# A change to a kernel

A Trainium2 kernel in raw Bass. Each change is traced through the code before it is run; then its result is given, and at the end why.

## The inputs

From the reference program:

~~~python
kernel_name = 'mk_sandwich_d1_jaxref_r4_669de5'
~~~

The reference program's inputs, by name, type and shape:

~~~text
L0_attn_x: float32 [1, 4096, 256]
L0_attn_w_qkv: float32 [256, 768]
L0_attn_b_qkv: float32 [768]
L0_attn_w_proj: float32 [256, 256]
L0_attn_b_proj: float32 [256]
L0_ffn_q_proj_w: float32 [128, 256]
L0_ffn_router_w: float32 [48, 128]
L0_ffn_aux_keys: float32 [1024, 128]
L0_ffn_aux_values: float32 [1024, 256]
L0_ffn_reliability_mask: float32 [1024]
L0_ffn_unc_w1: float32 [64, 256]
L0_ffn_unc_b1: float32 [64]
L0_ffn_unc_w2: float32 [1, 64]
L0_ffn_unc_b2: float32 [1]
L0_ffn_gate_w1: float32 []
L0_ffn_gate_bias: float32 []
~~~

## The kernel

This version passes the check below. Parts that the changes do not touch are left out, as marked.

~~~python
from contextlib import ExitStack
import concourse.bass as bass
from concourse import mybir
F32 = mybir.dt.float32
BF16 = mybir.dt.bfloat16
ALU = mybir.AluOpType
ACT = mybir.ActivationFunctionType
AX = mybir.AxisListType
P = 128
CH = 512
EPS = 1e-5
NB = 3
SLOT_Q = [0, 0, 1, 0, 1, 2]
SLOT_K = [0, 1, 0, 2, 1, 0]
TAKEN = -3.0e38
def sandwich_kernel(nc, x, w_qkv, b_qkv, w_proj, b_proj, q_proj_w, router_w, aux_keys, aux_values,
                    reliability_mask, unc_w1, unc_b1, unc_w2, unc_b2, gate_w1, gate_bias, out):
    _, T, C = x.shape
    H = 16
    D = C // H
    NT = T // P
    NC = T // CH
    TPC = CH // P
    CC = C // P
    BOT = q_proj_w.shape[0]
    RD = router_w.shape[0]
    N = aux_keys.shape[0]
    NV = N // P
    F1 = unc_w1.shape[0]
    SCALE = float(D) ** -0.5
    RSQ = float(RD) ** -0.5
    ROWS = 6 * D
    MROWS = 3
    KG = NT // 2
    AHEAD = 2
    PAIRS = NC // 2
    ITS = H * PAIRS
    LEAD = 6
    W3_LOADS = 14
    MASKROW = 64
    assert ROWS == 96 and C == 256 and T == 4096 and BOT == P and RD <= MASKROW and N == 1024
    x_t = x[0].rearrange("(t p) c -> p t c", p=P)
    out_t = out[0].rearrange("(t p) c -> p t c", p=P)
    parts_dram = nc.dram_tensor("qk_parts", (2, 3, C, T), BF16, kind="Internal").ap()
    with ExitStack() as ctx:
        def sb(name, shape, dt=F32):
            return ctx.enter_context(nc.sbuf_tensor(name, shape, dt))
        def sem(name):
            return ctx.enter_context(nc.semaphore(name))
        ps = ctx.enter_context(nc.psum_tensor("ps", [P, 8, CH], F32))
        x_sb = sb("x_sb", [P, NT, C])
        v_all = sb("v_all", [P, NT * C])
        attn = sb("attn", [P, NC * TPC * C + 8 * D])
        work = sb("work", [P, 8192])
        q_raw = sb("q_raw", [P, NB * T // 2])
        k_raw = sb("k_raw", [P, NB * T // 2])
        v_head = sb("v_head", [P, NB, NT, 32])
        o_sb = sb("o_sb", [P, CH])
        ident = sb("ident", [P, P])
        ident_bf = sb("ident_bf", [P, P], BF16)
        sel = sb("sel", [P, 2 * (D + 1)])
# ... lines 62 to 70 left out
        nm_parts = sb("nm_parts", [P, TPC, MROWS], BF16)
        rinv = sb("rinv", [P, TPC, 2])
        lead = sb("lead", [P, 1])
        q_stack = q_raw[:, :].bitcast(BF16).rearrange("p (b t) -> p b t", b=NB)
        k_stack = k_raw[:, :].bitcast(BF16).rearrange("p (b t) -> p b t", b=NB)
        v_rows = v_all[:, :].rearrange("p (t c) -> p t c", c=C)
        xn = work[:, 0:1024].rearrange("p (t c) -> p t c", t=TPC)
        wqkv = work[:, 2048:3584].rearrange("p (k n) -> p k n", k=CC)
        qk_f32 = k_raw[:, 0:4 * CH].rearrange("p (g t) -> p g t", g=4)
        qk_rest = k_raw[:, 4 * CH:8 * CH].rearrange("p (g t) -> p g t", g=4)
        qk_part = q_raw[:, 0:6 * CH].bitcast(BF16).rearrange("p (g r t) -> p g r t", g=4, r=3)
        bv = work[:, 3584:4096].rearrange("p (a c) -> p a c", a=2)
        bqk = work[:, 4096:4100]
        xnT = attn[:, 0:NC * CC * CH].rearrange("p (c k t) -> p c k t", c=NC, k=CC)
        v_src = [work[:, 1024 * b:1024 * (b + 1)].rearrange("p (k t) -> p k t", k=CC) for b in range(2)]
        probs = work[:, :].rearrange("p (r j t) -> p r j t", r=4, j=4)
        v_head_flat = v_head[:, :, :, :].rearrange("p b t d -> p (b t d)")
        stage_a = v_head_flat[:, 1024:2048].rearrange("p (t c) -> p t c", t=TPC)
        aT = v_head_flat[:, 2048:3072].rearrange("p (k t) -> p k t", k=CC)
        stage_h = work[:, 3072:4096].rearrange("p (t c) -> p t c", t=TPC)
        hT = work[:, 4096:5120].rearrange("p (k t) -> p k t", k=CC)
        queryT = work[:, 5120:5632]
# ... lines 93 to 98 left out
        picked = [v.rearrange("p (a n) -> p a n", a=2) for v in picked_flat]
        wts = [v.rearrange("p (a n) -> p a n", a=2) for v in wts_flat]
        sc_bank = [4, 6]
        values = k_raw[:, 2048:4096].rearrange("p (v c) -> p v c", v=NV)
        rkT = k_raw[:, 4096:5120]
        wproj = k_raw[:, 5120:5632].rearrange("p (k n) -> p k n", k=CC)
        bproj = k_raw[:, 5632:6144].rearrange("p (a c) -> p a c", a=2)
        keys = q_raw[:, 2048:3072].rearrange("p (v c) -> p v c", v=NV)
        keysT = q_raw[:, 3072:4096]
        qpw = q_raw[:, 4096:4352]
        qpT = q_raw[:, 4352:4608].rearrange("p (k n) -> p k n", k=CC)
        routw = q_raw[:, 4608:4736]
        routT = q_raw[:, 4736:4736 + RD]
        u1w = q_raw[:, 4800:5056]
        u1T = q_raw[:, 5056:5184].rearrange("p (k n) -> p k n", k=CC)
        ones = q_raw[:, 5184:5312]
        small = q_raw[:, 5312:5376]
        u1b, u2w, u2b, gw, gb = (small[:, i:i + 1] for i in range(5))
        lvs, lvm, lvr = (small[:, i:i + 1] for i in range(5, 8))
        nbias, wsum, wrec = (small[:, i:i + TPC] for i in range(8, 8 + 3 * TPC, TPC))
        lv, learned, gate, gtmp = (q_raw[:, i:i + NT] for i in range(5376, 5376 + 4 * NT, NT))
        top8 = q_raw[:, 5504:5536].rearrange("p (i e) -> p i e", i=TPC)
        o_mv = q_raw[:, 5536:5568].rearrange("p (b t s) -> p b t s", b=4, s=2)
        o_rstd, o_nmean, o_shift = (q_raw[:, i:i + 16].rearrange("p (b t) -> p b t", b=4) for i in range(5568, 5616, 16))
        wT = q_raw[:, 0:1024].rearrange("p (v t) -> p v t", v=NV)
        wT2 = q_raw[:, 0:1024].rearrange("p (a n) -> p a n", a=2)
        attn_h = attn[:, 8 * D:].rearrange("p (h t d) -> p h t d", h=H, t=NT)
        def agg_tile(n):
            return attn_h[:, :, bass.ds(n, 1), :].rearrange("p h a d -> p (h a) d")
# ... lines 128 to 131 left out
        consts = sem("consts")
# ... lines 133 to 139 left out
        xnT_ready = sem("xnT_ready")
        qk_ready = sem("qk_ready")
        f_ready = sem("f_ready")
        split_own = sem("split_own")
        two_parts = sem("two_parts")
        split_done = sem("split_done")
        parts_out = [sem(f"parts_out{g}") for g in range(4)]
        vsrc_ready = sem("vsrc_ready")
# ... lines 148 to 150 left out
        stack_in = [sem(f"stack_in{b}") for b in range(NB)]
        s_ready = sem("s_ready")
        exp_done = sem("exp_done")
# ... lines 154 to 157 left out
        vhead_ready = sem("vhead_ready")
        pv_done = sem("pv_done")
# ... lines 160 to 166 left out
        pool_passed = sem("pool_passed")
        pe_passed = sem("pe_passed")
# ... lines 169 to 176 left out
        aT_ready = sem("aT_ready")
# ... lines 178 to 216 left out
        CREDIT = {exp_done: 2, max_used: 2, pv_done: 4, o_evac: 1, comb_used: 1, nmparts_ready: 1, negmax_ready: 1,
# ... lines 218 to 223 left out
        def _(sp):
            for c in range(NC):
                sp.dma_start(x_sb[:, TPC * c:TPC * (c + 1), :], x_t[:, TPC * c:TPC * (c + 1), :]).then_inc(x_in[min(c, 2)], 16)
            with sp.Fori(0, NC) as c:
                for g in range(4):
                    sp.wait_ge(split_done, c * 4 + (g + 1 + CREDIT[split_done]))
                    dst = parts_dram[g // 2, :, (g % 2) * P:(g % 2 + 1) * P, bass.ds(c * CH, CH)]
                    sp.dma_start(dst.rearrange("r f t -> f r t"), qk_part[:, g, :, :]).then_inc(parts_out[g], 16)
            for g in range(4):
                sp.wait_ge(parts_out[g], 16 * (NC + 1))
            def load_stack(h, b):
                for s in range(6):
                    for stack, qk, part in ((k_stack, 1, SLOT_K[s]), (q_stack, 0, SLOT_Q[s])):
                        sp.dma_start(stack[D * s:D * (s + 1), b, 0:T], parts_dram[qk, part, bass.ds(h * D, D), :]
                                     ).then_inc(stack_in[b], 16)
            for b in range(NB):
                load_stack(b, b)
            with sp.Fori(1, H // NB) as r:
                for b in range(NB):
                    sp.wait_ge(pv_done, r * (NB * PAIRS * KG) + ((b - 2) * PAIRS * KG + CREDIT[pv_done]))
                    load_stack(r * NB + b, b)
            sp.wait_ge(pv_done, (H - 3) * PAIRS * KG + CREDIT[pv_done])
            load_stack(H - 1, (H - 1) % NB)
            sp.wait_ge(pv_done, (ITS - PAIRS) * KG + CREDIT[pv_done])
            sp.wait_ge(w3_init, 2)
            for dst, src in (
                (wproj, w_proj.rearrange("(k p) n -> p k n", p=P)),
# ... lines 251 to 272 left out
        def _(pool):
# ... lines 274 to 291 left out
            def powers(n, own, rs):
                pool.sem_inc(pool_passed, 1)
                pool.tensor_scalar(veps[:, 0:TPC], mv[:, 0:TPC, 1], EPS, None, ALU.add).then_inc(own, 1)
                pool.wait_ge(own, n)
                pool.tensor_tensor(rstd[:, 0:TPC], veps[:, 0:TPC], minus_half[:, 0:TPC], ALU.pow).then_inc(rs, 1)
            def x_powers(c):
                pool.wait_ge(st_done, c + 1)
                powers(c + 1, rstd_own, rstd_done)
            def third_part(c, g):
                pool.wait_ge(two_parts, c * 4 + (g + 1))
                pool.tensor_tensor(qk_part[:, g, 2, :], qk_rest[:, g, :], qk_part[:, g, 1, :],
                                   ALU.subtract).then_inc(split_done, 1)
            x_powers(0)
            x_powers(1)
            with pool.Fori(0, NC - 2) as c:
                third_part(c, 0)
                third_part(c, 1)
                x_powers(c + 2)
                third_part(c, 2)
                third_part(c, 3)
            with pool.Fori(NC - 2, NC) as c:
                for g in range(4):
                    third_part(c, g)
            pool.memset(sel[:], 0.0).then_inc(consts, 1)
            pool.memset(o_sb[:], 1.0).then_inc(consts, 1)
            pool.memset(v_head[:], 0.0).then_inc(consts, 1)
            pool.wait_ge(consts, 7)
            pool.memset(k_stack[ROWS:ROWS + MROWS, :, :], 1.0).then_inc(consts, 1)
            pool.wait_ge(consts, 8)
            pool.memset(v_head[:, :, :, D], 1.0).then_inc(consts, 1)
            pool.wait_ge(consts, 9)
            for j in range(4):
                half = sel[:, (j // 2) * (D + 1):(j // 2 + 1) * (D + 1)]
                pool.affine_select(out=half, in_=half, compare_op=ALU.not_equal, fill=1.0, base=-32 * j,
                                   pattern=[[-1, D + 1]], channel_multiplier=1).then_inc(consts, 1)
                pool.wait_ge(consts, 10 + j)
            def copy_v(h, b):
                pool.tensor_copy(v_head[:, b, :, 0:D], v_rows[:, :, bass.ds(h * D, D)]).then_inc(vhead_ready, 1)
            with pool.Fori(0, NC) as c:
                for j in range(2):
                    pool.wait_ge(v_evac, c * 2 + (j + 1 + CREDIT[v_evac]))
                    pair = v_rows[:, bass.ds(c * TPC + 2 * j, 2), :]
                    pool.tensor_tensor(pair, pair, bv, ALU.add).then_inc(v_biased, 1)
            pool.wait_ge(v_biased, 2 * NC)
            copy_v(0, 0)
            def split_max(mi):
                pool.wait_ge(negmax_ready, mi + 1 + CREDIT[negmax_ready])
                pool.wait_ge(mrow_ready, mi + CREDIT[mrow_ready])
                pool.sem_inc(pool_passed, 1)
                pool.tensor_copy(nm_parts[:, :, 0], negmax[:, :]).then_inc(pool_own, 1)
                pool.wait_ge(pool_own, mi * 4 + 1)
                pool.tensor_tensor(nm_rest[:, 0, :], negmax[:, :], nm_parts[:, :, 0], ALU.subtract).then_inc(pool_own, 1)
                pool.wait_ge(pool_own, mi * 4 + 2)
                pool.sem_inc(pool_passed, 1)
                pool.tensor_copy(nm_parts[:, :, 1], nm_rest[:, 0, :]).then_inc(pool_own, 1)
                pool.wait_ge(pool_own, mi * 4 + 3)
                pool.tensor_tensor(nm_rest[:, 1, :], nm_rest[:, 0, :], nm_parts[:, :, 1], ALU.subtract).then_inc(pool_own, 1)
                pool.wait_ge(pool_own, mi * 4 + 4)
                pool.sem_inc(pool_passed, 1)
                pool.tensor_copy(nm_parts[:, :, 2], nm_rest[:, 1, :]).then_inc(nmparts_ready, 1)
            with pool.Fori(0, AHEAD) as c:
                split_max(c)
            with pool.Fori(0, H // NB) as r:
                for b in range(NB):
                    pool.wait_ge(pv_done, r * (NB * PAIRS * KG) + (b * PAIRS * KG + CREDIT[pv_done]))
                    pool.sem_inc(pool_passed, 1)
                    copy_v(r * NB + (b + 1), (b + 1) % NB)
                    with pool.Fori(0, NC) as c:
                        split_max(r * (NB * NC) + c + (b * NC + AHEAD))
            pool.wait_ge(pv_done, (ITS - PAIRS) * KG + CREDIT[pv_done])
            pool.memset(rkT, 0.0).then_inc(w3_init, 1)
            pool.memset(ones, 1.0).then_inc(w3_init, 1)
            with pool.Fori(H * NC - NC + AHEAD, H * NC) as c:
                split_max(c)
# ... lines 366 to 372 left out
            def block_powers(c):
                for k in range(2):
                    pool.wait_ge(var_ready, c * 2 + (k + 1))
                    powers(c * 2 + (k + 1), pow_own, rs_ready)
# ... lines 377 to 415 left out
        def _(act):
            act.wait_ge(primed, 1)
            act.activation(lead[:, :], ident[:, 0:1], ACT.Copy)
            def move_xnT(c):
                act.wait_ge(t_ready, c + 1)
                act.activation(xnT[:, bass.ds(c, 1), :, :].rearrange("p a k t -> p (a k) t"), ps[:, 0:2, :],
                               ACT.Copy).then_inc(xnT_ready, 1)
            def evacuate_qk(c, g):
                act.wait_ge(qk_ready, c * 4 + (g + 1))
                act.wait_ge(split_done, c * 4 + (g + 1))
                act.wait_ge(parts_out[g], c * 16 + 16)
                act.activation(qk_f32[:, g, :], ps[:, 2 + g, :], ACT.Identity,
                               bias=bqk[:, g:g + 1]).then_inc(f_ready, 1)
                act.activation(qk_part[:, g, 0, :], ps[:, 2 + g, :], ACT.Identity,
                               bias=bqk[:, g:g + 1]).then_inc(f_ready, 1)
            move_xnT(0)
            act.wait_ge(w_in, 48)
# ... lines 433 to 439 left out
            def copy_xnT(c, b):
                act.wait_ge(v_ready, c * 2 + (CREDIT[v_ready] - 2))
                act.activation(v_src[b], xnT[:, bass.ds(c, 1), :, :].rearrange("p a k t -> p (a k) t"),
                               ACT.Copy).then_inc(vsrc_ready, 1)
            def evacuate_v(c):
                for j in range(2):
                    act.wait_ge(v_ready, c * 2 + (j + 1 + CREDIT[v_ready]))
                    act.activation(v_rows[:, bass.ds(c * TPC + 2 * j, 2), :],
                                   ps[:, 4 + j, :].rearrange("p (a c) -> p a c", a=2), ACT.Copy).then_inc(v_evac, 1)
# ... lines 449 to 455 left out
            evacuate_v(NC - 1)
            def move_max_row(b, c, n):
                act.wait_ge(mrow_ready, n + 1 + CREDIT[mrow_ready])
                act.activation(q_stack[ROWS:ROWS + MROWS, b, bass.ds(c * CH, CH)], ps[0:MROWS, 7, :],
                               ACT.Copy).then_inc(mrow_done, 1)
            def exponential(g, i, it):
                if i == 0:
                    act.wait_ge(pv_done, it * KG + (g + 1))
                act.wait_ge(s_ready, it * (4 * KG) + (4 * g + i + 1))
                act.activation(probs[:, g % 4, i, :], ps[:, 4 + i % 2, :], ACT.Exp, scale=SCALE).then_inc(exp_done, 1)
            def move_aT(c):
                act.wait_ge(aT_psum, c + 1 + CREDIT[aT_psum])
                act.wait_ge(y_psum, c * 2 + CREDIT[y_psum])
                act.activation(aT, ps[:, 0:2, :], ACT.Copy).then_inc(aT_ready, 1)
            def attend(it, next_row, move_after={}):
                for g in range(KG):
                    for i in range(4):
                        if g in (8, KG - 1) and i == 2 and next_row:
                            odd = g // (KG - 1)
                            move_max_row(next_row[0], next_row[1] + odd, it * 2 + (2 + odd))
                        if g or i >= 2:
                            exponential(g, i, it)
                    if g in move_after:
                        move_aT(move_after[g])
                if next_row:
                    exponential(0, 0, it + 1)
                    exponential(0, 1, it + 1)
                act.wait_ge(pv_done, it * KG + (KG + CREDIT[pv_done]))
                act.wait_ge(comb_ready, it + 1)
                act.activation(o_sb[:, :], ps[:, 6, :], ACT.Copy).then_inc(o_evac, 1)
            move_max_row(0, 0, 0)
            move_max_row(0, 1, 1)
            exponential(0, 0, 0)
            exponential(0, 1, 0)
            with act.Fori(0, H // NB) as r:
                for b in range(NB):
                    first = r * (NB * PAIRS) + b * PAIRS
                    with act.Fori(0, PAIRS - 1) as j:
                        attend(first + j, (b, j * 2 + 2))
                    attend(first + (PAIRS - 1), ((b + 1) % NB, 0))
            with act.Fori(0, PAIRS - 1) as j:
                attend(j + (H - 1) * PAIRS, (0, j * 2 + 2))
            attend(ITS - 1, None, {5: 0, 12: 1})
            def move_wT(c, i):
                n = c * TPC + i
                act.wait_ge(wT_psum, n + 1 + CREDIT[wT_psum])
                act.wait_ge(agg_psum, n + CREDIT[agg_psum])
                act.activation(wT2, ps[:, 0:2, :], ACT.Copy).then_inc(wT_ready, 1)
            def exponentials(c, i):
                n = c * TPC + i
# ... lines 506 to 509 left out
            def stage_block(c):
                act.wait_ge(h_ready, c + 1)
                act.wait_ge(hT_psum, c + CREDIT[hT_psum])
                act.activation(stage_h, v_rows[:, bass.ds(c * TPC, TPC), :], ACT.Copy).then_inc(stage_h_ready, 1)
# ... lines 514 to 549 left out
        def _(dve):
# ... lines 551 to 560 left out
            def x_tile(c, i):
                return x_sb[:, bass.ds(c * TPC + i, 1), :].rearrange("p a c -> p (a c)")
            def x_stats(c):
                tile_stats(lambda i: x_tile(c, i), c, st_own).then_inc(st_done, 1)
            def norm_chunk(c):
                dve.wait_ge(rstd_done, c + 1)
                for i in range(TPC):
                    dve.tensor_scalar(xn[:, i, :], x_tile(c, i), mv[:, i, 0:1], rstd[:, i:i + 1],
                                      ALU.subtract, ALU.mult).then_inc(xn_ready, 1)
            def split(c, g):
                f, rest, part = qk_f32[:, g, :], qk_rest[:, g, :], qk_part[:, g, :, :]
                dve.wait_ge(f_ready, c * 8 + (2 * (g + 1) + CREDIT[f_ready]))
                dve.tensor_tensor(rest, f, part[:, 0, :], ALU.subtract).then_inc(split_own, 1)
                dve.wait_ge(split_own, c * 4 + (g + 1))
                dve.tensor_copy(part[:, 1, :], rest).then_inc(two_parts, 1)
            dve.wait_ge(x_in[0], 16)
            x_stats(0)
            dve.wait_ge(primed, 1)
# ... lines 579 to 620 left out
            def h_tile(c, i):
                return v_rows[:, bass.ds(c * TPC + i, 1), :].rearrange("p a c -> p (a c)")
            def project_out(c):
                for j in range(2):
                    dve.wait_ge(y_psum, c * 2 + (j + 1 + CREDIT[y_psum]))
                    dve.tensor_tensor(v_rows[:, bass.ds(c * TPC + 2 * j, 2), :], ps[:, 2 + j, :].rearrange("p (a c) -> p a c", a=2),
                                      bproj, ALU.add).then_inc(y_evac, 1)
            def projected_stats(c):
                dve.wait_ge(y_evac, c * 2 + (2 + CREDIT[y_evac]))
                tile_stats(lambda i: h_tile(c, i), c * 7, y_own).then_inc(var_ready, 1)
# ... lines 631 to 639 left out
            def block_stats(c):
                dve.wait_ge(y_own, c * 7 + 3)
                tile_stats(lambda i: x_tile(c, i), c * 7 + 3, y_own).then_inc(var_ready, 1)
# ... lines 643 to 735 left out
            def step(sem_, n, ins):
                ins.then_inc(sem_, 1)
                dve.wait_ge(sem_, n)
# ... lines 739 to 779 left out
        def _(pe):
# ... lines 781 to 793 left out
            def xnT_block(c, k):
                return xnT[:, bass.ds(c, 1), k, :].rearrange("p a t -> p (a t)")
            def project_v(c, b, j):
                pe.wait_ge(vsrc_ready, c + 1)
                pe.wait_ge(v_evac, c * 2 + (j + 1))
                for a in range(2):
                    i = 2 * j + a
                    for k in range(CC):
                        last = pe.matmul(ps[:, 4 + j, C * a:C * (a + 1)], v_src[b][:, k, P * i:P * (i + 1)],
                                         wqkv[:, k, 2 * C:3 * C], start=(k == 0), stop=(k == CC - 1))
                last.then_inc(v_ready, 1)
# ... lines 805 to 821 left out
            def max_pair(k, mi, b1, c):
                pe.wait_ge(max_used, mi * 16 + (k + 1))
                for e in range(2):
                    last = pe.matmul(ps[:, 2 * (k % 2) + e, :], q_stack[0:ROWS, b1, bass.ds(c * CH + (k // 4) * P, P)],
                                     k_stack[0:ROWS, b1, CH * (2 * (k % 4) + e):CH * (2 * (k % 4) + e + 1)],
                                     start=True, stop=True)
                last.then_inc(m_ready, 1)
            def score(g, i, it, b, j):
                pe.wait_ge(exp_done, it * (4 * KG) + (4 * g + i + 1))
                tile = 2 * g + i % 2
                pe.matmul(ps[:, 4 + i % 2, :], k_stack[0:ROWS + MROWS, b, P * tile:P * (tile + 1)],
                          q_stack[0:ROWS + MROWS, b, bass.ds(j * (2 * CH) + (i // 2) * CH, CH)],
                          start=True, stop=True).then_inc(s_ready, 1)
            def weighted_values(g, it, b):
                pe.wait_ge(exp_done, it * (4 * KG) + (4 * g + 4 + CREDIT[exp_done]))
                if g == 0:
                    pe.wait_ge(o_evac, it + 1)
                for i in range(4):
                    last = pe.matmul(ps[32 * i:32 * i + 32, 6, :], v_head[:, b, 2 * g + i % 2, :], probs[:, g % 4, i, :],
                                     start=(g == 0), stop=(g == KG - 1))
                last.then_inc(pv_done, 1)
            def combine(it):
                pe.wait_ge(o_evac, it + 1)
                pe.wait_ge(comb_used, it + 1)
                for i in range(TPC):
                    last = pe.matmul(ps[:, 7, 64 * i:64 * i + 2 * (D + 1)], o_sb[:, P * i:P * (i + 1)], sel[:, :],
                                     start=True, stop=True)
                last.then_inc(comb_ready, 1)
            def max_row(n, combined):
                pe.wait_ge(nmparts_ready, n + 1 + CREDIT[nmparts_ready])
                pe.wait_ge(mrow_done, n + CREDIT[mrow_done])
                pe.wait_ge(comb_used, combined + CREDIT[comb_used])
                for i in range(TPC):
                    last = pe.matmul(ps[0:MROWS, 7, P * i:P * (i + 1)], nm_parts[:, i, :], ident_bf[:, :],
                                     start=True, stop=True)
                last.then_inc(mrow_ready, 1)
            def first_scores(it, b, j):
                pe.wait_ge(mrow_done, it * 2 + (1 + CREDIT[mrow_done]))
                score(0, 0, it, b, j)
                score(0, 1, it, b, j)
            def attend(it, b, j, ahead, following, extra={}):
                for g in range(KG):
                    if g:
                        score(g, 0, it, b, j)
                        score(g, 1, it, b, j)
                        weighted_values(g - 1, it, b)
                    else:
                        pe.wait_ge(mrow_done, it * 2 + (2 + CREDIT[mrow_done]))
                    score(g, 2, it, b, j)
                    score(g, 3, it, b, j)
                    for p in (LEAD + 2 * g, LEAD + 2 * g + 1):
                        if p // 16 < len(ahead):
                            max_pair(p % 16, it * 2 + (AHEAD + p // 16), *ahead[p // 16])
                    if g == 1:
                        combine(it)
                    if g in (7, KG - 2) and following:
                        max_row(it * 2 + (AHEAD + g // (KG - 2)), it + 1)
                    if g in extra:
                        extra[g]()
                if following:
                    first_scores(it + 1, *following)
                weighted_values(KG - 1, it, b)
            pe.wait_ge(stack_in[0], 16 * 12)
            with pe.Fori(0, AHEAD) as c:
                for k in range(16):
                    max_pair(k, c, 0, c)
                    if k % 4 == 1:
                        project_v(c * 2 + (NC // 2 + k // 8), k // 8, k // 4 % 2)
            max_row(0, 0)
            for k in range(LEAD):
                max_pair(k, AHEAD, 0, AHEAD)
            max_row(1, 0)
            pe.wait_ge(vhead_ready, 1)
            first_scores(0, 0, 0)
            with pe.Fori(0, H // NB) as r:
                for b in range(NB):
                    first = r * (NB * PAIRS) + b * PAIRS
                    b1 = (b + 1) % NB
                    pe.wait_ge(vhead_ready, r * NB + (b + 1))
                    pe.sem_inc(pe_passed, 1)
                    with pe.Fori(0, PAIRS - 2) as j:
                        attend(first + j, b, j, [(b, j * 2 + c) for c in (2, 3, 4)], (b, j + 1))
                    pe.wait_ge(stack_in[b1], (r + 1 + (b + 1) // NB) * (16 * 12))
                    attend(first + (PAIRS - 2), b, PAIRS - 2, [(b, NC - 2), (b, NC - 1), (b1, 0)], (b, PAIRS - 1))
                    attend(first + (PAIRS - 1), b, PAIRS - 1, [(b1, 0), (b1, 1), (b1, 2)], (b1, 0))
            def transpose_weights():
                pe.wait_ge(w3_in, 16 * W3_LOADS)
                pe.wait_ge(max_used, H * NC * 16 + CREDIT[max_used])
                for v in range(NV):
                    pe.transpose(ps[:, v // 4, P * (v % 4):P * (v % 4 + 1)], keys[:, v, :], ident[:, :])
                for k in range(CC):
                    pe.transpose(ps[:, 2, P * k:P * (k + 1)], qpw[:, P * k:P * (k + 1)], ident[:, :])
                    pe.transpose(ps[:, 2, 3 * P + F1 * k:3 * P + F1 * (k + 1)], u1w[0:F1, P * k:P * (k + 1)],
                                 ident[0:F1, 0:F1])
                pe.transpose(ps[:, 2, 2 * P:2 * P + RD], routw[0:RD, :], ident[0:RD, 0:RD]).then_inc(w3_t, 1)
            def route_keys():
                pe.wait_ge(w3_e, 4)
# ... lines 919 to 921 left out
            def attn_transpose(c):
                pe.wait_ge(stage_a_ready, c + 1)
                transpose_chunk(stage_a, aT_psum)
            def project_out(c, j):
                pe.wait_ge(aT_ready, c + 1)
                pe.wait_ge(y_evac, c * 2 + (j + 1))
                for a in range(2):
                    i = 2 * j + a
                    for k in range(CC):
                        last = pe.matmul(ps[:, 2 + j, C * a:C * (a + 1)], aT[:, k, P * i:P * (i + 1)], wproj[:, k, :],
                                         start=(k == 0), stop=(k == CC - 1))
                last.then_inc(y_psum, 1)
            def first_transpose():
                pe.wait_ge(w3_e, 6)
                attn_transpose(0)
            first = (H - 1) * PAIRS
            pe.wait_ge(vhead_ready, H)
            with pe.Fori(0, PAIRS - 2) as j:
                attend(j + first, 0, j, [(0, j * 2 + c) for c in (2, 3, 4)], (0, j + 1))
            attend(ITS - 2, 0, PAIRS - 2, [(0, NC - 2), (0, NC - 1)], (0, PAIRS - 1))
            attend(ITS - 1, 0, PAIRS - 1, [], None,
                   {1: transpose_weights, 3: route_keys, 5: first_transpose, 7: lambda: project_out(0, 0),
# ... lines 944 to 1011 left out
INPUTS = ["L0_attn_x", "L0_attn_w_qkv", "L0_attn_b_qkv", "L0_attn_w_proj", "L0_attn_b_proj", "L0_ffn_q_proj_w",
          "L0_ffn_router_w", "L0_ffn_aux_keys", "L0_ffn_aux_values", "L0_ffn_reliability_mask", "L0_ffn_unc_w1",
          "L0_ffn_unc_b1", "L0_ffn_unc_w2", "L0_ffn_unc_b2", "L0_ffn_gate_w1", "L0_ffn_gate_bias"]
def kernel(**inputs):
# ... lines 1016 to 1020 left out
    for name in INPUTS:
        a = np.ascontiguousarray(inputs[name])
        arrays[name] = a
        args.append(nc.dram_tensor(name, a.shape, mybir.dt.from_np(a.dtype), kind="ExternalInput").ap())
    shape = arrays["L0_attn_x"].shape
    args.append(nc.dram_tensor("out", shape, F32, kind="ExternalOutput").ap())
# ... lines 1027 to 1030 left out
~~~

## The check

Each version is built for the chip and then run in the instruction-level simulator with its race detector on. The run must end, and the outputs must be finite and agree with the reference within bounds. A version can fail by a data race, a semaphore race, a deadlock, NaN or inf, wrong values, a read of memory that it has not written, or a refusal by the build. The simulator fills memory that was never written with NaN and refuses most reads of bytes that still belong to an earlier tile. The race detector takes semaphore waits and drains, with what follows from them, as order. Queue order serves between TensorE's matmuls and transposes, except in the row-tile case below; on another engine it does not order a compute instruction's write after an earlier compute instruction's read, whatever the distance. It also counts as data races, when nothing orders them, two engines on one PSUM bank and 32-partition quadrant, reads included; two matmuls from different row tiles of one tiling mode into one bank and quadrant; and two Pool instructions in which different Q7 cores both read or both write the same 16 partitions, the cores being counted from each operand's start partition. A wait on an engine's compute instruction covers its earlier compute instructions. Most reads of SBUF or PSUM bytes last written under another tensor's name are refused, padding included.

## Change 1, to the kernel above

~~~diff
--- before.py
+++ after.py
@@ -3,15 +3,18 @@
 from concourse import mybir
 F32 = mybir.dt.float32
 BF16 = mybir.dt.bfloat16
+F32R = mybir.dt.float32r
 ALU = mybir.AluOpType
 ACT = mybir.ActivationFunctionType
 AX = mybir.AxisListType
 P = 128
 CH = 512
 EPS = 1e-5
-NB = 3
-SLOT_Q = [0, 0, 1, 0, 1, 2]
-SLOT_K = [0, 1, 0, 2, 1, 0]
+NB = 2
+HALF = 64
+SLOT_ROW = [0, 16, 48, 64, 80, 96]
+SLOT_Q = [0, 0, 1, 0, 0, 1]
+SLOT_K = [0, 1, 0, 0, 1, 0]
 TAKEN = -3.0e38
 def sandwich_kernel(nc, x, w_qkv, b_qkv, w_proj, b_proj, q_proj_w, router_w, aux_keys, aux_values,
                     reliability_mask, unc_w1, unc_b1, unc_w2, unc_b2, gate_w1, gate_bias, out):
@@ -29,8 +32,10 @@
     F1 = unc_w1.shape[0]
     SCALE = float(D) ** -0.5
     RSQ = float(RD) ** -0.5
-    ROWS = 6 * D
+    ROWS = 3 * D
+    MROW = 2 * D
     MROWS = 3
+    LOADS = 2 * len(SLOT_ROW)
     KG = NT // 2
     AHEAD = 2
     PAIRS = NC // 2
@@ -38,10 +43,10 @@
     LEAD = 6
     W3_LOADS = 14
     MASKROW = 64
-    assert ROWS == 96 and C == 256 and T == 4096 and BOT == P and RD <= MASKROW and N == 1024
+    assert D == 16 and H % NB == 0 and C == 256 and T == 4096 and BOT == P and RD <= MASKROW and N == 1024
     x_t = x[0].rearrange("(t p) c -> p t c", p=P)
     out_t = out[0].rearrange("(t p) c -> p t c", p=P)
-    parts_dram = nc.dram_tensor("qk_parts", (2, 3, C, T), BF16, kind="Internal").ap()
+    parts_dram = nc.dram_tensor("qk_parts", (2, 2, C, T), F32, kind="Internal").ap()
     with ExitStack() as ctx:
         def sb(name, shape, dt=F32):
             return ctx.enter_context(nc.sbuf_tensor(name, shape, dt))
@@ -51,10 +56,17 @@
         x_sb = sb("x_sb", [P, NT, C])
         v_all = sb("v_all", [P, NT * C])
         attn = sb("attn", [P, NC * TPC * C + 8 * D])
-        work = sb("work", [P, 8192])
-        q_raw = sb("q_raw", [P, NB * T // 2])
-        k_raw = sb("k_raw", [P, NB * T // 2])
+        work = sb("work", [P, 6656])
+        q_at = nc.sbuf_base
+        q_stack = sb("q_stack", [P, NB, T], F32R)
+        k_at = nc.sbuf_base
+        k_stack = sb("k_stack", [P, NB, T], F32R)
+        q_raw = nc.alloc_sbuf_tensor_at("q_raw", [P, NB * T], F32, offset=q_at)
+        k_raw = nc.alloc_sbuf_tensor_at("k_raw", [P, NB * T], F32, offset=k_at)
+        qk_part = nc.alloc_sbuf_tensor_at("qk_part", [P, 4, 2, CH], F32R, offset=q_at)
+        qk_high = nc.alloc_sbuf_tensor_at("qk_high", [P, 4, 2, CH], F32, offset=q_at)
         v_head = sb("v_head", [P, NB, NT, 32])
+        aT = sb("aT", [P, CC, CH])
         o_sb = sb("o_sb", [P, CH])
         ident = sb("ident", [P, P])
         ident_bf = sb("ident_bf", [P, P], BF16)
@@ -71,22 +83,17 @@
         nm_parts = sb("nm_parts", [P, TPC, MROWS], BF16)
         rinv = sb("rinv", [P, TPC, 2])
         lead = sb("lead", [P, 1])
-        q_stack = q_raw[:, :].bitcast(BF16).rearrange("p (b t) -> p b t", b=NB)
-        k_stack = k_raw[:, :].bitcast(BF16).rearrange("p (b t) -> p b t", b=NB)
         v_rows = v_all[:, :].rearrange("p (t c) -> p t c", c=C)
         xn = work[:, 0:1024].rearrange("p (t c) -> p t c", t=TPC)
         wqkv = work[:, 2048:3584].rearrange("p (k n) -> p k n", k=CC)
         qk_f32 = k_raw[:, 0:4 * CH].rearrange("p (g t) -> p g t", g=4)
-        qk_rest = k_raw[:, 4 * CH:8 * CH].rearrange("p (g t) -> p g t", g=4)
-        qk_part = q_raw[:, 0:6 * CH].bitcast(BF16).rearrange("p (g r t) -> p g r t", g=4, r=3)
         bv = work[:, 3584:4096].rearrange("p (a c) -> p a c", a=2)
         bqk = work[:, 4096:4100]
         xnT = attn[:, 0:NC * CC * CH].rearrange("p (c k t) -> p c k t", c=NC, k=CC)
         v_src = [work[:, 1024 * b:1024 * (b + 1)].rearrange("p (k t) -> p k t", k=CC) for b in range(2)]
-        probs = work[:, :].rearrange("p (r j t) -> p r j t", r=4, j=4)
+        probs = work[:, 0:2 * 4 * CH].rearrange("p (r j t) -> p r j t", r=2, j=4)
         v_head_flat = v_head[:, :, :, :].rearrange("p b t d -> p (b t d)")
         stage_a = v_head_flat[:, 1024:2048].rearrange("p (t c) -> p t c", t=TPC)
-        aT = v_head_flat[:, 2048:3072].rearrange("p (k t) -> p k t", k=CC)
         stage_h = work[:, 3072:4096].rearrange("p (t c) -> p t c", t=TPC)
         hT = work[:, 4096:5120].rearrange("p (k t) -> p k t", k=CC)
         queryT = work[:, 5120:5632]
@@ -99,27 +106,27 @@
         picked = [v.rearrange("p (a n) -> p a n", a=2) for v in picked_flat]
         wts = [v.rearrange("p (a n) -> p a n", a=2) for v in wts_flat]
         sc_bank = [4, 6]
-        values = k_raw[:, 2048:4096].rearrange("p (v c) -> p v c", v=NV)
-        rkT = k_raw[:, 4096:5120]
-        wproj = k_raw[:, 5120:5632].rearrange("p (k n) -> p k n", k=CC)
-        bproj = k_raw[:, 5632:6144].rearrange("p (a c) -> p a c", a=2)
-        keys = q_raw[:, 2048:3072].rearrange("p (v c) -> p v c", v=NV)
-        keysT = q_raw[:, 3072:4096]
-        qpw = q_raw[:, 4096:4352]
-        qpT = q_raw[:, 4352:4608].rearrange("p (k n) -> p k n", k=CC)
-        routw = q_raw[:, 4608:4736]
-        routT = q_raw[:, 4736:4736 + RD]
-        u1w = q_raw[:, 4800:5056]
-        u1T = q_raw[:, 5056:5184].rearrange("p (k n) -> p k n", k=CC)
-        ones = q_raw[:, 5184:5312]
-        small = q_raw[:, 5312:5376]
+        values = k_raw[:, 4096:6144].rearrange("p (v c) -> p v c", v=NV)
+        rkT = k_raw[:, 6144:7168]
+        wproj = k_raw[:, 7168:7680].rearrange("p (k n) -> p k n", k=CC)
+        bproj = k_raw[:, 7680:8192].rearrange("p (a c) -> p a c", a=2)
+        keys = q_raw[:, 4096:5120].rearrange("p (v c) -> p v c", v=NV)
+        keysT = q_raw[:, 5120:6144]
+        qpw = q_raw[:, 6144:6400]
+        qpT = q_raw[:, 6400:6656].rearrange("p (k n) -> p k n", k=CC)
+        routw = q_raw[:, 6656:6784]
+        routT = q_raw[:, 6784:6784 + RD]
+        u1w = q_raw[:, 6848:7104]
+        u1T = q_raw[:, 7104:7232].rearrange("p (k n) -> p k n", k=CC)
+        ones = q_raw[:, 7232:7360]
+        small = q_raw[:, 7360:7424]
         u1b, u2w, u2b, gw, gb = (small[:, i:i + 1] for i in range(5))
         lvs, lvm, lvr = (small[:, i:i + 1] for i in range(5, 8))
         nbias, wsum, wrec = (small[:, i:i + TPC] for i in range(8, 8 + 3 * TPC, TPC))
-        lv, learned, gate, gtmp = (q_raw[:, i:i + NT] for i in range(5376, 5376 + 4 * NT, NT))
-        top8 = q_raw[:, 5504:5536].rearrange("p (i e) -> p i e", i=TPC)
-        o_mv = q_raw[:, 5536:5568].rearrange("p (b t s) -> p b t s", b=4, s=2)
-        o_rstd, o_nmean, o_shift = (q_raw[:, i:i + 16].rearrange("p (b t) -> p b t", b=4) for i in range(5568, 5616, 16))
+        lv, learned, gate, gtmp = (q_raw[:, i:i + NT] for i in range(7424, 7424 + 4 * NT, NT))
+        top8 = q_raw[:, 7552:7584].rearrange("p (i e) -> p i e", i=TPC)
+        o_mv = q_raw[:, 7584:7616].rearrange("p (b t s) -> p b t s", b=4, s=2)
+        o_rstd, o_nmean, o_shift = (q_raw[:, i:i + 16].rearrange("p (b t) -> p b t", b=4) for i in range(7616, 7664, 16))
         wT = q_raw[:, 0:1024].rearrange("p (v t) -> p v t", v=NV)
         wT2 = q_raw[:, 0:1024].rearrange("p (a n) -> p a n", a=2)
         attn_h = attn[:, 8 * D:].rearrange("p (h t d) -> p h t d", h=H, t=NT)
@@ -140,8 +147,7 @@
         xnT_ready = sem("xnT_ready")
         qk_ready = sem("qk_ready")
         f_ready = sem("f_ready")
-        split_own = sem("split_own")
-        two_parts = sem("two_parts")
+        rows_set = sem("rows_set")
         split_done = sem("split_done")
         parts_out = [sem(f"parts_out{g}") for g in range(4)]
         vsrc_ready = sem("vsrc_ready")
@@ -228,22 +234,20 @@
                 for g in range(4):
                     sp.wait_ge(split_done, c * 4 + (g + 1 + CREDIT[split_done]))
                     dst = parts_dram[g // 2, :, (g % 2) * P:(g % 2 + 1) * P, bass.ds(c * CH, CH)]
-                    sp.dma_start(dst.rearrange("r f t -> f r t"), qk_part[:, g, :, :]).then_inc(parts_out[g], 16)
+                    sp.dma_start(dst.rearrange("r f t -> f r t"), qk_high[:, g, :, :]).then_inc(parts_out[g], 16)
             for g in range(4):
                 sp.wait_ge(parts_out[g], 16 * (NC + 1))
             def load_stack(h, b):
-                for s in range(6):
-                    for stack, qk, part in ((k_stack, 1, SLOT_K[s]), (q_stack, 0, SLOT_Q[s])):
-                        sp.dma_start(stack[D * s:D * (s + 1), b, 0:T], parts_dram[qk, part, bass.ds(h * D, D), :]
+                for row, pq, pk in zip(SLOT_ROW, SLOT_Q, SLOT_K):
+                    for stack, qk, part in ((k_stack, 1, pk), (q_stack, 0, pq)):
+                        sp.dma_start(stack[row:row + D, b, 0:T].bitcast(F32), parts_dram[qk, part, bass.ds(h * D, D), :]
                                      ).then_inc(stack_in[b], 16)
-            for b in range(NB):
-                load_stack(b, b)
+            load_stack(0, 1)
+            load_stack(1, 0)
             with sp.Fori(1, H // NB) as r:
-                for b in range(NB):
-                    sp.wait_ge(pv_done, r * (NB * PAIRS * KG) + ((b - 2) * PAIRS * KG + CREDIT[pv_done]))
-                    load_stack(r * NB + b, b)
-            sp.wait_ge(pv_done, (H - 3) * PAIRS * KG + CREDIT[pv_done])
-            load_stack(H - 1, (H - 1) % NB)
+                for u in range(NB):
+                    sp.wait_ge(pv_done, r * (NB * PAIRS * KG) + ((u - 1) * PAIRS * KG + CREDIT[pv_done]))
+                    load_stack(r * NB + u, 1 - u)
             sp.wait_ge(pv_done, (ITS - PAIRS) * KG + CREDIT[pv_done])
             sp.wait_ge(w3_init, 2)
             for dst, src in (
@@ -297,34 +301,26 @@
             def x_powers(c):
                 pool.wait_ge(st_done, c + 1)
                 powers(c + 1, rstd_own, rstd_done)
-            def third_part(c, g):
-                pool.wait_ge(two_parts, c * 4 + (g + 1))
-                pool.tensor_tensor(qk_part[:, g, 2, :], qk_rest[:, g, :], qk_part[:, g, 1, :],
-                                   ALU.subtract).then_inc(split_done, 1)
-            x_powers(0)
-            x_powers(1)
-            with pool.Fori(0, NC - 2) as c:
-                third_part(c, 0)
-                third_part(c, 1)
-                x_powers(c + 2)
-                third_part(c, 2)
-                third_part(c, 3)
-            with pool.Fori(NC - 2, NC) as c:
-                for g in range(4):
-                    third_part(c, g)
+            with pool.Fori(0, NC) as c:
+                x_powers(c)
             pool.memset(sel[:], 0.0).then_inc(consts, 1)
             pool.memset(o_sb[:], 1.0).then_inc(consts, 1)
             pool.memset(v_head[:], 0.0).then_inc(consts, 1)
             pool.wait_ge(consts, 7)
-            pool.memset(k_stack[ROWS:ROWS + MROWS, :, :], 1.0).then_inc(consts, 1)
+            pool.memset(v_head[:, :, :, D], 1.0).then_inc(consts, 1)
             pool.wait_ge(consts, 8)
-            pool.memset(v_head[:, :, :, D], 1.0).then_inc(consts, 1)
-            pool.wait_ge(consts, 9)
             for j in range(4):
                 half = sel[:, (j // 2) * (D + 1):(j // 2 + 1) * (D + 1)]
                 pool.affine_select(out=half, in_=half, compare_op=ALU.not_equal, fill=1.0, base=-32 * j,
                                    pattern=[[-1, D + 1]], channel_multiplier=1).then_inc(consts, 1)
-                pool.wait_ge(consts, 10 + j)
+                pool.wait_ge(consts, 9 + j)
+            pool.wait_ge(split_done, 4 * NC + CREDIT[split_done])
+            pool.memset(k_stack[MROW:MROW + D, :, :].bitcast(F32), 0.0).then_inc(rows_set, 1)
+            for g in range(4):
+                pool.wait_ge(parts_out[g], 16 * (NC + 1))
+            pool.memset(q_stack[MROW:MROW + D, :, :].bitcast(F32), 0.0).then_inc(rows_set, 1)
+            pool.wait_ge(rows_set, 2)
+            pool.memset(k_stack[MROW:MROW + MROWS, :, :].bitcast(F32), 1.0).then_inc(rows_set, 1)
             def copy_v(h, b):
                 pool.tensor_copy(v_head[:, b, :, 0:D], v_rows[:, :, bass.ds(h * D, D)]).then_inc(vhead_ready, 1)
             with pool.Fori(0, NC) as c:
@@ -333,7 +329,7 @@
                     pair = v_rows[:, bass.ds(c * TPC + 2 * j, 2), :]
                     pool.tensor_tensor(pair, pair, bv, ALU.add).then_inc(v_biased, 1)
             pool.wait_ge(v_biased, 2 * NC)
-            copy_v(0, 0)
+            copy_v(0, 1)
             def split_max(mi):
                 pool.wait_ge(negmax_ready, mi + 1 + CREDIT[negmax_ready])
                 pool.wait_ge(mrow_ready, mi + CREDIT[mrow_ready])
@@ -351,13 +347,16 @@
                 pool.tensor_copy(nm_parts[:, :, 2], nm_rest[:, 1, :]).then_inc(nmparts_ready, 1)
             with pool.Fori(0, AHEAD) as c:
                 split_max(c)
-            with pool.Fori(0, H // NB) as r:
-                for b in range(NB):
-                    pool.wait_ge(pv_done, r * (NB * PAIRS * KG) + (b * PAIRS * KG + CREDIT[pv_done]))
-                    pool.sem_inc(pool_passed, 1)
-                    copy_v(r * NB + (b + 1), (b + 1) % NB)
-                    with pool.Fori(0, NC) as c:
-                        split_max(r * (NB * NC) + c + (b * NC + AHEAD))
+            def next_head(h, b):
+                pool.wait_ge(pv_done, h * (PAIRS * KG) + CREDIT[pv_done])
+                pool.sem_inc(pool_passed, 1)
+                copy_v(h + 1, 1 - b)
+                with pool.Fori(0, NC) as c:
+                    split_max(h * NC + c + AHEAD)
+            with pool.Fori(0, H // NB - 1) as r:
+                next_head(r * NB, 1)
+                next_head(r * NB + 1, 0)
+            next_head(H - 2, 1)
             pool.wait_ge(pv_done, (ITS - PAIRS) * KG + CREDIT[pv_done])
             pool.memset(rkT, 0.0).then_inc(w3_init, 1)
             pool.memset(ones, 1.0).then_inc(w3_init, 1)
@@ -456,17 +455,17 @@
             evacuate_v(NC - 1)
             def move_max_row(b, c, n):
                 act.wait_ge(mrow_ready, n + 1 + CREDIT[mrow_ready])
-                act.activation(q_stack[ROWS:ROWS + MROWS, b, bass.ds(c * CH, CH)], ps[0:MROWS, 7, :],
+                act.activation(q_stack[MROW:MROW + MROWS, b, bass.ds(c * CH, CH)], ps[0:MROWS, 7, :],
                                ACT.Copy).then_inc(mrow_done, 1)
             def exponential(g, i, it):
                 if i == 0:
-                    act.wait_ge(pv_done, it * KG + (g + 1))
+                    act.wait_ge(pv_done, it * KG + (g - 1 + CREDIT[pv_done]))
                 act.wait_ge(s_ready, it * (4 * KG) + (4 * g + i + 1))
-                act.activation(probs[:, g % 4, i, :], ps[:, 4 + i % 2, :], ACT.Exp, scale=SCALE).then_inc(exp_done, 1)
+                act.activation(probs[:, g % 2, i, :], ps[:, 4 + i % 2, :], ACT.Exp, scale=SCALE).then_inc(exp_done, 1)
             def move_aT(c):
                 act.wait_ge(aT_psum, c + 1 + CREDIT[aT_psum])
                 act.wait_ge(y_psum, c * 2 + CREDIT[y_psum])
-                act.activation(aT, ps[:, 0:2, :], ACT.Copy).then_inc(aT_ready, 1)
+                act.activation(aT[:, :, :], ps[:, 0:2, :], ACT.Copy).then_inc(aT_ready, 1)
             def attend(it, next_row, move_after={}):
                 for g in range(KG):
                     for i in range(4):
@@ -483,16 +482,19 @@
                 act.wait_ge(pv_done, it * KG + (KG + CREDIT[pv_done]))
                 act.wait_ge(comb_ready, it + 1)
                 act.activation(o_sb[:, :], ps[:, 6, :], ACT.Copy).then_inc(o_evac, 1)
-            move_max_row(0, 0, 0)
-            move_max_row(0, 1, 1)
+            act.wait_ge(rows_set, 2)
+            move_max_row(1, 0, 0)
+            move_max_row(1, 1, 1)
             exponential(0, 0, 0)
             exponential(0, 1, 0)
-            with act.Fori(0, H // NB) as r:
-                for b in range(NB):
-                    first = r * (NB * PAIRS) + b * PAIRS
-                    with act.Fori(0, PAIRS - 1) as j:
-                        attend(first + j, (b, j * 2 + 2))
-                    attend(first + (PAIRS - 1), ((b + 1) % NB, 0))
+            def attend_head(h, b):
+                with act.Fori(0, PAIRS - 1) as j:
+                    attend(h * PAIRS + j, (b, j * 2 + 2))
+                attend(h * PAIRS + (PAIRS - 1), (1 - b, 0))
+            with act.Fori(0, H // NB - 1) as r:
+                attend_head(r * NB, 1)
+                attend_head(r * NB + 1, 0)
+            attend_head(H - 2, 1)
             with act.Fori(0, PAIRS - 1) as j:
                 attend(j + (H - 1) * PAIRS, (0, j * 2 + 2))
             attend(ITS - 1, None, {5: 0, 12: 1})
@@ -568,11 +570,9 @@
                     dve.tensor_scalar(xn[:, i, :], x_tile(c, i), mv[:, i, 0:1], rstd[:, i:i + 1],
                                       ALU.subtract, ALU.mult).then_inc(xn_ready, 1)
             def split(c, g):
-                f, rest, part = qk_f32[:, g, :], qk_rest[:, g, :], qk_part[:, g, :, :]
                 dve.wait_ge(f_ready, c * 8 + (2 * (g + 1) + CREDIT[f_ready]))
-                dve.tensor_tensor(rest, f, part[:, 0, :], ALU.subtract).then_inc(split_own, 1)
-                dve.wait_ge(split_own, c * 4 + (g + 1))
-                dve.tensor_copy(part[:, 1, :], rest).then_inc(two_parts, 1)
+                dve.tensor_tensor(qk_part[:, g, 1, :], qk_f32[:, g, :], qk_high[:, g, 0, :],
+                                  ALU.subtract).then_inc(split_done, 1)
             dve.wait_ge(x_in[0], 16)
             x_stats(0)
             dve.wait_ge(primed, 1)
@@ -822,22 +822,23 @@
             def max_pair(k, mi, b1, c):
                 pe.wait_ge(max_used, mi * 16 + (k + 1))
                 for e in range(2):
-                    last = pe.matmul(ps[:, 2 * (k % 2) + e, :], q_stack[0:ROWS, b1, bass.ds(c * CH + (k // 4) * P, P)],
-                                     k_stack[0:ROWS, b1, CH * (2 * (k % 4) + e):CH * (2 * (k % 4) + e + 1)],
+                    last = pe.matmul(ps[:, 2 * (k % 2) + e, :],
+                                     q_stack[HALF:HALF + ROWS, b1, c * CH + (k // 4) * P:c * CH + (k // 4 + 1) * P],
+                                     k_stack[HALF:HALF + ROWS, b1, CH * (2 * (k % 4) + e):CH * (2 * (k % 4) + e + 1)],
                                      start=True, stop=True)
                 last.then_inc(m_ready, 1)
             def score(g, i, it, b, j):
                 pe.wait_ge(exp_done, it * (4 * KG) + (4 * g + i + 1))
                 tile = 2 * g + i % 2
-                pe.matmul(ps[:, 4 + i % 2, :], k_stack[0:ROWS + MROWS, b, P * tile:P * (tile + 1)],
-                          q_stack[0:ROWS + MROWS, b, bass.ds(j * (2 * CH) + (i // 2) * CH, CH)],
-                          start=True, stop=True).then_inc(s_ready, 1)
+                at = j * (2 * CH) + (i // 2) * CH
+                pe.matmul(ps[:, 4 + i % 2, :], k_stack[0:HALF, b, P * tile:P * (tile + 1)],
+                          q_stack[0:HALF, b, at:at + CH], start=True, stop=True).then_inc(s_ready, 1)
             def weighted_values(g, it, b):
                 pe.wait_ge(exp_done, it * (4 * KG) + (4 * g + 4 + CREDIT[exp_done]))
                 if g == 0:
                     pe.wait_ge(o_evac, it + 1)
                 for i in range(4):
-                    last = pe.matmul(ps[32 * i:32 * i + 32, 6, :], v_head[:, b, 2 * g + i % 2, :], probs[:, g % 4, i, :],
+                    last = pe.matmul(ps[32 * i:32 * i + 32, 6, :], v_head[:, b, 2 * g + i % 2, :], probs[:, g % 2, i, :],
                                      start=(g == 0), stop=(g == KG - 1))
                 last.then_inc(pv_done, 1)
             def combine(it):
@@ -860,18 +861,21 @@
                 score(0, 0, it, b, j)
                 score(0, 1, it, b, j)
             def attend(it, b, j, ahead, following, extra={}):
+                def max_ahead(p):
+                    if p // 16 < len(ahead):
+                        max_pair(p % 16, it * 2 + (AHEAD + p // 16), *ahead[p // 16])
                 for g in range(KG):
                     if g:
                         score(g, 0, it, b, j)
+                        max_ahead(LEAD + 2 * g)
                         score(g, 1, it, b, j)
                         weighted_values(g - 1, it, b)
                     else:
                         pe.wait_ge(mrow_done, it * 2 + (2 + CREDIT[mrow_done]))
+                        max_ahead(LEAD + 2 * g)
                     score(g, 2, it, b, j)
+                    max_ahead(LEAD + 2 * g + 1)
                     score(g, 3, it, b, j)
-                    for p in (LEAD + 2 * g, LEAD + 2 * g + 1):
-                        if p // 16 < len(ahead):
-                            max_pair(p % 16, it * 2 + (AHEAD + p // 16), *ahead[p // 16])
                     if g == 1:
                         combine(it)
                     if g in (7, KG - 2) and following:
@@ -881,29 +885,35 @@
                 if following:
                     first_scores(it + 1, *following)
                 weighted_values(KG - 1, it, b)
-            pe.wait_ge(stack_in[0], 16 * 12)
-            with pe.Fori(0, AHEAD) as c:
+            def attend_head(h, b):
+                first = h * PAIRS
+                pe.wait_ge(vhead_ready, h + 1)
+                pe.sem_inc(pe_passed, 1)
+                for j in range(PAIRS - 2):
+                    attend(first + j, b, j, [(b, j * 2 + c) for c in (2, 3, 4)], (b, j + 1))
+                return first
+            def next_loaded(h, b, n):
+                first = attend_head(h, b)
+                pe.wait_ge(stack_in[1 - b], n * (16 * LOADS))
+                attend(first + (PAIRS - 2), b, PAIRS - 2, [(b, NC - 2), (b, NC - 1), (1 - b, 0)], (b, PAIRS - 1))
+                attend(first + (PAIRS - 1), b, PAIRS - 1, [(1 - b, 0), (1 - b, 1), (1 - b, 2)], (1 - b, 0))
+            pe.wait_ge(stack_in[1], 16 * LOADS)
+            for c in range(AHEAD):
                 for k in range(16):
-                    max_pair(k, c, 0, c)
+                    max_pair(k, c, 1, c)
                     if k % 4 == 1:
                         project_v(c * 2 + (NC // 2 + k // 8), k // 8, k // 4 % 2)
             max_row(0, 0)
             for k in range(LEAD):
-                max_pair(k, AHEAD, 0, AHEAD)
+                max_pair(k, AHEAD, 1, AHEAD)
             max_row(1, 0)
             pe.wait_ge(vhead_ready, 1)
-            first_scores(0, 0, 0)
-            with pe.Fori(0, H // NB) as r:
-                for b in range(NB):
-                    first = r * (NB * PAIRS) + b * PAIRS
-                    b1 = (b + 1) % NB
-                    pe.wait_ge(vhead_ready, r * NB + (b + 1))
-                    pe.sem_inc(pe_passed, 1)
-                    with pe.Fori(0, PAIRS - 2) as j:
-                        attend(first + j, b, j, [(b, j * 2 + c) for c in (2, 3, 4)], (b, j + 1))
-                    pe.wait_ge(stack_in[b1], (r + 1 + (b + 1) // NB) * (16 * 12))
-                    attend(first + (PAIRS - 2), b, PAIRS - 2, [(b, NC - 2), (b, NC - 1), (b1, 0)], (b, PAIRS - 1))
-                    attend(first + (PAIRS - 1), b, PAIRS - 1, [(b1, 0), (b1, 1), (b1, 2)], (b1, 0))
+            pe.wait_ge(rows_set, 3)
+            first_scores(0, 1, 0)
+            with pe.Fori(0, H // NB - 1) as r:
+                next_loaded(r * NB, 1, r + 1)
+                next_loaded(r * NB + 1, 0, r + 2)
+            next_loaded(H - 2, 1, H // NB)
             def transpose_weights():
                 pe.wait_ge(w3_in, 16 * W3_LOADS)
                 pe.wait_ge(max_used, H * NC * 16 + CREDIT[max_used])
@@ -934,10 +944,7 @@
             def first_transpose():
                 pe.wait_ge(w3_e, 6)
                 attn_transpose(0)
-            first = (H - 1) * PAIRS
-            pe.wait_ge(vhead_ready, H)
-            with pe.Fori(0, PAIRS - 2) as j:
-                attend(j + first, 0, j, [(0, j * 2 + c) for c in (2, 3, 4)], (0, j + 1))
+            attend_head(H - 1, 0)
             attend(ITS - 2, 0, PAIRS - 2, [(0, NC - 2), (0, NC - 1)], (0, PAIRS - 1))
             attend(ITS - 1, 0, PAIRS - 1, [], None,
                    {1: transpose_weights, 3: route_keys, 5: first_transpose, 7: lambda: project_out(0, 0),
~~~

### Trace

1. Hunks, in order.
 - Constants: F32R, NB 3→2, HALF, SLOT_ROW; ROWS=48, MROW=32, LOADS=12. `parts_dram` becomes (2,2,C,T) F32.
 - Buffers: `work` 8192→6656; `q_stack`/`k_stack` become allocated F32R tensors; `q_raw`, `k_raw`, `qk_part`, `qk_high` are placed over them; `aT` gets its own tensor; `probs` has 2 slots; late views move to columns 4096 and above.
 - Semaphores: `split_own`, `two_parts` go; `rows_set` comes.
 - SP: stores `qk_high`, loads stacks by SLOT_ROW, head h into slot 1-(h%2).
 - Pool: third part removed, `consts` one fewer, stack row memsets, `next_head`.
 - ACT: MROW, `rows_set` wait, `probs` g%2 with a new `pv_done` count.
 - DVE: one-instruction `split`.
 - PE: scores on rows 0:64, maxima on rows 64:112, interleaving, unrolled j.

2. Space, in bytes per partition. The large tensors after the change: `x_sb` 32768, `v_all` 32768, `attn` 33280, `work` 26624, stacks 32768 each, `v_head` 8192, `aT` 4096: 203264. Adding `o_sb` 2048, `ident` 512, `ident_bf` 256 and `sel` 136 gives 206216. Usable space is about 212992. Lines 62 to 70 are left out, so the total cannot be formed; about 6.7 KB remains for what appear to be small tensors. No refusal follows from the printed lines.

3. Does the two-slot `probs` get overwritten early? `exponential` waits `pv_done >= it*KG + g - 1 + 4`, and the priming credit is 4. So g=2 needs 1 real completion, group 0, which read slot 0. For g=15 it needs group 13, slot 1. For the next iteration's g=0 it needs KG-1 completions, through group 14, which read slot 0; group 15 uses slot 1. At the start, g=0 waits for 3 and the credit already gives 4. PE issues `weighted_values(g - 1)` before `score(g, 2)`, so ACT never waits on something behind its own later output. Closed by that count.

4. Stack rows. Scores read 0:64: slots at 0, 16 and 48, plus rows 32:48 from the memsets. Pool zeroes 32:48 of `k_stack` and `q_stack`, waits `rows_set` 2, then sets `k_stack` 32:35 to 1.0. ACT writes `q_stack` 32:35 after `rows_set` 2. PE's first score waits `rows_set` 3. Rows 64:112 come from slots 64, 80 and 96. Every row that is read is written under the stack's own name. The products are high×high, high×low and low×high on both sets. Closed.

5. Stack writes against the setup staging. Pool waits all `split_done` before clearing `k_stack` bytes that `qk_f32` held, and all `parts_out` before clearing `q_stack`. SP also waits all `parts_out` before `load_stack`. The last store follows its split, so `qk_f32` is finished as well. Closed by those waits.

6. Slot reuse. At r=1, u=0, SP waits for 32·... with PAIRS=4, KG=16: r·128 − 64 + 4 = 68, so head 0's 64 groups are done, and head 2 goes into slot 1. Head 0's maxima also precede its scores. At r=7, u=1 the wait is 900, 896 groups, 14 heads; head 15 goes into slot 0, last used by head 13. `next_loaded(14, 1, 8)` waits `stack_in[0]` for 8·192; slot 0 receives heads 1,3,…,15, eight loads. Closed. Late weights lie at columns 4096 and above, slot 1, free after head 14; `stage_a` lies in `v_head` slot 1. Closed.

7. Row tiles and banks. Maxima on rows 64:112 write banks 0 to 3; scores on rows 0:64 write banks 4 and 5. No bank is shared between them. The Trainium skill takes the row tile from the operand's start partition, and both starts, 0 and 64, are permitted ones. `project_v` writes banks 4 and 5 before the first score. Closed for the printed lines.

8. `consts`. Four increments precede; Pool adds 3, 1 and 4, so the last wait is 9+3=12, met. Any wait by another engine in the left-out lines cannot be judged.

9. `split`. ACT writes the high part after `parts_out[g]` c·16+16 and `split_done` c·4+g+1. DVE waits `f_ready` for both ACT writes of g, then subtracts and increments `split_done`; SP then stores. For c=0, g=0 the DVE wait is 2 plus the credit. For c=7, g=3 it is 56+8 plus credit. The order is sound: high part, low part, store. The next ACT write waits for the store. No data race here.

10. Is each of these bytes read under the name that wrote it? ACT writes `qk_part[:, g, 0, :]`. The new names are separate tensors: `qk_part = nc.alloc_sbuf_tensor_at("qk_part", ...)` and `qk_high = nc.alloc_sbuf_tensor_at("qk_high", ...)`, both at `offset=q_at`. DVE then executes `dve.tensor_tensor(qk_part[:, g, 1, :], qk_f32[:, g, :], qk_high[:, g, 0, :], ...)`. For g=0 the bytes read are q_at+0 to q_at+2047, last written as `qk_part` and read as `qk_high`. Nothing ever writes through `qk_high`.

11. Could a bitcast view make them one name? Elsewhere the change uses `.bitcast(F32)` on `q_stack`, which keeps the tensor; `qk_high` is not such a view. The check refuses a DVE read of bytes last written under another tensor's name, so the very first `split(0, 0)` meets it, on every schedule. The SP store of `qk_high[:, g, :, :]` repeats it, both parts having been written under `qk_part`.

12. Other aliases. `qk_f32` is written and read as `k_raw`; late weights are written and read as `q_raw` or `k_raw`. `aT` is written by ACT before PE reads it. These close.

13. F32R operands. Stack bytes arrive by DMA and memset under `.bitcast(F32)`, while the matmuls read F32R. The high part was rounded by ACT's F32R output. Whether the builder wants more is not stated by the Trainium skill, so this stays a lesser doubt.

14. Weighing. The waits, slots, banks and counts hold. The cross-name read in step 10 is certain from the first chunk and precedes every stack access; the builder doubt in step 13 is only possible. The forecast is a refused read in the simulator, at DVE's first read of `qk_high`.

Verdict before the run: it reads memory that it has not written, or goes out of bounds (chance of passing: 23 in 100).

### Result

The version read memory that it had not written, or went out of bounds.

~~~text
RuntimeError: Attempt to read data for sbuf tensor qk_high_52 (id: 15) accessed memory that's potentially conflicting with
  - qk_part_51 (line 66, 
~~~

## Trying a fix

Steps 10 and 11 found this fault. The refused read is of `qk_high_52` (id 15); its bytes conflict with `qk_part_51`, whose allocation the message places at line 66 before it is cut. The repair makes `qk_high` a bitcast view, serving DVE and SP together.

~~~diff
--- before.py
+++ after.py
@@ -65,5 +65,5 @@
         k_raw = nc.alloc_sbuf_tensor_at("k_raw", [P, NB * T], F32, offset=k_at)
         qk_part = nc.alloc_sbuf_tensor_at("qk_part", [P, 4, 2, CH], F32R, offset=q_at)
-        qk_high = nc.alloc_sbuf_tensor_at("qk_high", [P, 4, 2, CH], F32, offset=q_at)
+        qk_high = qk_part[:, :, :, :].bitcast(F32)
         v_head = sb("v_head", [P, NB, NT, 32])
         aT = sb("aT", [P, CC, CH])
~~~

Both the subtraction in `split` and the store on SP now read `qk_part` under its own name, as F32; shape and bytes stay the same, and no semaphore count or space total moves. The same form of bitcast is already built for the stacks. The remaining risk is a fault hidden so far: a left-out wait on `consts` or `pe_passed`, a left-out view of the smaller `work`, or the precision of the F32R products. A pass is more likely than not. Chance of passing: 77 in 100.

The patched version failed with a data race.

~~~text
RaceCondition: Serialization hazard (Pool instruction with Q7 core 0 writing SBUF partitions 32-47 then Pool instruction with Q7 core 2 writing SBUF partitions 32-47): the earlier instruction is Pool instruction #48 and engine Pool is only synchronized with Pool instructions through #47 when the current instruction issues; two Q7 cores both reading, or both writing, the same 16 SBUF partitions at the same time can corrupt data and hang the Pool engine (seen on trn2 hardware). Make the Pool engine wait for the earlier instruction's completion before it issues the current one.
Earlier instruction:
I-348 :  PL Memset wait:S[rows_set]>=2 out=[dt.float32@k_stack_set+262144:[[8192, 3], [1, 8192]]] mode=Const constant=1065353216  update:S[rows_set]++1
Current instruction:
[cut]
~~~

### A second try, on top of the first

The first cause was right and its fault is gone; another now shows. Pool instruction #48 (I-348) is the `k_stack[MROW:MROW + MROWS, :, :]` memset to 1.0: constant 1065353216, offset 262144 = 32 × 8192. Starting at partition 32, it writes 32-47 with core 0. The cut current instruction writes them with core 2, so its operand starts at partition 0, likely the first `pair` addition into `v_rows`. Pool is synchronised only through #47, because `wait_ge(rows_set, 2)` covers the two zeroing memsets and nothing waits for the third. The change moved this memset behind the last `consts` wait; before, it stood at partition 96 and `wait_ge(consts, 8)` followed. The repair supplies a Pool wait for 3 right after it, ahead of every full-height Pool write. The entry into these memsets is already closed by `consts` 12.

~~~diff
--- before.py
+++ after.py
@@ -322,4 +322,5 @@
             pool.wait_ge(rows_set, 2)
             pool.memset(k_stack[MROW:MROW + MROWS, :, :].bitcast(F32), 1.0).then_inc(rows_set, 1)
+            pool.wait_ge(rows_set, 3)
             def copy_v(h, b):
                 pool.tensor_copy(v_head[:, b, :, 0:D], v_rows[:, :, bass.ds(h * D, D)]).then_inc(vhead_ready, 1)
~~~

The wait is met by the memset just before it, so it cannot deadlock, and it covers all three row memsets before core 2 writes partitions 32-47. The third increment still follows Pool's wait for 2, so ACT's wait for 2 stays sound. No count or space total changes. Attention has not yet been shown to run: hidden risks are an unordered access among the interleaved maxima, a left-out count, or F32R precision. Chance of passing: 76 in 100.

The patched version passed the check.

The run confirms the two patches together; the patched version was not run on a chip. The last patch cures the second fault and gives up only Pool issuing its next instruction before the memset ends. The first changed names, not bytes or waits. "nothing waits for the third" is false: PE has `pe.wait_ge(rows_set, 3)`; no Pool wait covered it. The message is cut before the current instruction, so that it is the first `pair` addition is inferred from the code.

## Why change 1 failed

The rule that decides the first fault comes from the check's statement: most reads of SBUF or PSUM bytes last written under another tensor's name are refused. Before the change, the part was a `.bitcast(BF16)` view of `q_raw`, so writer and reader shared one name.

By the code a chip would not be harmed by that fault: both names start at `q_at` with the same shape and 4-byte elements, and `f_ready` orders the read after the write. No chip run is shown (not run).

The second fault falls under the check's Pool rule: two Pool instructions race when nothing orders them and different Q7 cores both write the same 16 partitions, with the cores counted from each operand's start partition. The Trainium skill's page on GPSIMD says that consecutive Pool instructions are no barrier between the cores. A wait on PE does not hold back Pool's own next instruction. Before the change, Pool's own waits on `consts` stood between the row memset and what followed.

The trace in hindsight. The forecast was right about the first refusal: step 10 decided it, and step 11 excluded the bitcast explanation. The SP store named in step 11 has the same fault; the patched version mends it with the same view.

The trace did not forecast the second fault. Step 4 followed the row memsets to ACT and PE, and step 8 counted `consts`, but neither asked which Pool instruction comes next and which cores it uses. Step 14's summary that the waits hold was too wide for that reason.

The F32R doubt in step 13 is settled: the patched version fills the stacks through `.bitcast(F32)`, reads them as F32R and passes. The space doubt in step 2 is settled too, since the failing version was built before the simulator refused its read. Steps 7 and 8 were limited to printed lines; the pass shows no fault in the lines left out.

To carry over. When a change places several named tensors at one offset to obtain a second dtype, check for each read that the bytes were last written under that same name; a bitcast of one tensor keeps the name, a second allocation does not. When it moves a Pool write to another start partition or past a wait, also check that a Pool wait or an explicit drain of Pool orders it before a later Pool instruction in which a different Q7 core writes the same 16 partitions; two reads by different cores need the same order.
